# Layernorm statistics and refinement on the Vector engine: half-tile pipelining of three PSUM evacuations and a reordered shift computation, with semaphore counts rescaled

A Trainium2 kernel in raw Bass, reviewed for correctness before it was run.

## The reference

~~~python
import numpy as np
import jax
import jax.numpy as jnp
def _softmax(x, axis=-1):
    return jax.nn.softmax(x, axis=axis)
def _gelu(x):
    return jax.nn.gelu(x, approximate=True)
def _silu(x):
    return jax.nn.silu(x)
def _sigmoid(x):
    return jax.nn.sigmoid(x)
def _layernorm(x, axis=-1, eps=1e-5):
    m = jnp.mean(x, axis=axis, keepdims=True)
    v = jnp.var(x, axis=axis, keepdims=True)
    return (x - m) / jnp.sqrt(v + eps)
def _scatter_add(tgt, idx, src, axis=0):
    return tgt.at[idx].add(src)
def _segment_sum(src, seg, n):
    return jax.ops.segment_sum(src, seg, n)
kernel_name = 'mk_adj_ffn_d1_adj_256_a1fc56'
def setup_inputs(seed: int = 0):
    np.random.seed(seed)
    _w = jnp.asarray
    def _rec_inputs():
        import jax
        import jax.numpy as jnp
        _gk = jax.random.key(seed)
        x = -0.0005207 + 1.001 * jax.random.normal(jax.random.fold_in(_gk, 1), (128, 128, 256), jnp.float32)
        _a = jax.random.bernoulli(jax.random.fold_in(_gk, 2), 0.03125, (128, 128))
        _a = jnp.logical_or(_a, jnp.swapaxes(_a, -1, -2))
        _a = jnp.logical_or(_a, jnp.eye(128, dtype=bool))
        _af = _a.astype(jnp.float32)
        _af = _af * jax.random.uniform(jax.random.fold_in(_gk, 3), (128, 128), jnp.float32, 0.05, 32)
        adj = _af
        return x, adj
    x, adj = _rec_inputs()
    def _L0_gnn_setup():
        import jax, jax.numpy as jnp
        import numpy as np
        EPS_LN = 1e-05
        def _layernorm(x, g, b):
            mu = x.mean(-1, keepdims=True)
            var = ((x - mu) ** 2).mean(-1, keepdims=True)
            return (x - mu) / jnp.sqrt(var + EPS_LN) * g + b
        key = jax.random.key(seed)
        B, N, D, H = (4, 2048, 256, 4)
        hid = int(D * 2.0)
        ks = jax.random.split(key, 12)
        x = jax.random.normal(ks[0], (B, N, D), jnp.float32)
        Au = jax.random.uniform(ks[1], (N, N)) < 0.004
        A = jnp.logical_or(Au, Au.T)
        A = A.at[jnp.arange(N), jnp.arange(N)].set(False)
        Af = A.astype(jnp.float32)
        deg = Af.sum(axis=1)
        L = jnp.diag(deg) - Af
        adjacency = Af + jnp.eye(N, dtype=jnp.float32)
        s = lambda k, sh, f: jax.random.normal(k, sh, jnp.float32) * f
        sc = 1.0 / np.sqrt(D)
        Wc = s(ks[2], (D, D), sc)
        bc = jnp.zeros((D,), jnp.float32)
        Wq = s(ks[3], (D, D), sc)
        Wk = s(ks[4], (D, D), sc)
        Wv = s(ks[5], (D, D), sc)
        Wo = s(ks[6], (D, D), sc)
        bo = jnp.zeros((D,), jnp.float32)
        W1 = s(ks[7], (D, hid), sc)
        b1 = jnp.zeros((hid,), jnp.float32)
        W2 = s(ks[8], (hid, D), 1.0 / np.sqrt(hid))
        b2 = jnp.zeros((D,), jnp.float32)
        g1 = jnp.ones((D,), jnp.float32)
        be1 = jnp.zeros((D,), jnp.float32)
        g2 = jnp.ones((D,), jnp.float32)
        be2 = jnp.zeros((D,), jnp.float32)
        g3 = jnp.ones((D,), jnp.float32)
        be3 = jnp.zeros((D,), jnp.float32)
        return dict(x=x, L=L, adjacency=adjacency, Wc=Wc, bc=bc, g1=g1, be1=be1, Wq=Wq, Wk=Wk, Wv=Wv, Wo=Wo, bo=bo, g2=g2, be2=be2, W1=W1, b1=b1, W2=W2, b2=b2, g3=g3, be3=be3)
    _L0_gnn_all = _L0_gnn_setup()
    _L0_gnn_in = {k: v for k, v in _L0_gnn_all.items() if k in ('Wc', 'bc', 'g1', 'be1', 'Wq', 'Wk', 'Wv', 'Wo', 'bo', 'g2', 'be2', 'W1', 'b1', 'W2', 'b2', 'g3', 'be3', )}
    del _L0_gnn_all
    def _L0_ffn_setup():
        import jax, jax.numpy as jnp
        import numpy as np
        NUM_EXPERTS = 8
        TOP_K = 2
        B, S, D = (8, 8192, 256)
        def _moe(tokens, router_w, w1, b1, w2, b2):
            N = tokens.shape[0]
            E = router_w.shape[0]
            logits = tokens.astype(jnp.float32) @ router_w.astype(jnp.float32).T
            probs = jax.nn.softmax(logits, axis=-1)
            rw, re = jax.lax.top_k(probs, TOP_K)
            if TOP_K > 1:
                rw = rw / jnp.maximum(rw.sum(-1, keepdims=True), 1e-12)
            rw = rw.astype(tokens.dtype)
            combine = jnp.zeros((N, E), tokens.dtype).at[jnp.arange(N)[:, None], re].set(rw)
            out = tokens
            for e in range(E):
                h = jax.nn.gelu(tokens @ w1[e] + b1[e], approximate=False)
                y = h @ w2[e] + b2[e]
                out = out + combine[:, e:e + 1] * y
            return out
        key = jax.random.key(seed)
        ks = jax.random.split(key, 4)
        scale = 1.0 / np.sqrt(D).astype(np.float32)
        return {'input_embeddings': jax.random.normal(ks[0], (B, S, D), jnp.float32), 'router_w': jax.random.normal(ks[1], (NUM_EXPERTS, D), jnp.float32) * scale, 'w1': jax.random.normal(ks[2], (NUM_EXPERTS, D, D), jnp.float32) * scale, 'b1': jnp.zeros((NUM_EXPERTS, D), jnp.float32), 'w2': jax.random.normal(ks[3], (NUM_EXPERTS, D, D), jnp.float32) * scale, 'b2': jnp.zeros((NUM_EXPERTS, D), jnp.float32)}
    _L0_ffn_all = _L0_ffn_setup()
    _L0_ffn_in = {k: v for k, v in _L0_ffn_all.items() if k in ('router_w', 'w1', 'b1', 'w2', 'b2', )}
    del _L0_ffn_all
    return {
        "x": x,
        "adj": adj,
        "L0_gnn_Wc": _L0_gnn_in["Wc"],
        "L0_gnn_bc": _L0_gnn_in["bc"],
        "L0_gnn_g1": _L0_gnn_in["g1"],
        "L0_gnn_be1": _L0_gnn_in["be1"],
        "L0_gnn_Wq": _L0_gnn_in["Wq"],
        "L0_gnn_Wk": _L0_gnn_in["Wk"],
        "L0_gnn_Wv": _L0_gnn_in["Wv"],
        "L0_gnn_Wo": _L0_gnn_in["Wo"],
        "L0_gnn_bo": _L0_gnn_in["bo"],
        "L0_gnn_g2": _L0_gnn_in["g2"],
        "L0_gnn_be2": _L0_gnn_in["be2"],
        "L0_gnn_W1": _L0_gnn_in["W1"],
        "L0_gnn_b1": _L0_gnn_in["b1"],
        "L0_gnn_W2": _L0_gnn_in["W2"],
        "L0_gnn_b2": _L0_gnn_in["b2"],
        "L0_gnn_g3": _L0_gnn_in["g3"],
        "L0_gnn_be3": _L0_gnn_in["be3"],
        "L0_ffn_router_w": _L0_ffn_in["router_w"],
        "L0_ffn_w1": _L0_ffn_in["w1"],
        "L0_ffn_b1": _L0_ffn_in["b1"],
        "L0_ffn_w2": _L0_ffn_in["w2"],
        "L0_ffn_b2": _L0_ffn_in["b2"],
    }
def reference(x, adj, L0_gnn_Wc, L0_gnn_bc, L0_gnn_g1, L0_gnn_be1, L0_gnn_Wq, L0_gnn_Wk, L0_gnn_Wv, L0_gnn_Wo, L0_gnn_bo, L0_gnn_g2, L0_gnn_be2, L0_gnn_W1, L0_gnn_b1, L0_gnn_W2, L0_gnn_b2, L0_gnn_g3, L0_gnn_be3, L0_ffn_router_w, L0_ffn_w1, L0_ffn_b1, L0_ffn_w2, L0_ffn_b2):
    import jax
    import jax.numpy as jnp
    def _L0_gnn_ref(x, L, adjacency, Wc, bc, g1, be1, Wq, Wk, Wv, Wo, bo, g2, be2, W1, b1, W2, b2, g3, be3):
        import jax, jax.numpy as jnp
        import numpy as np
        EPS_LN = 1e-05
        def _layernorm(x, g, b):
            mu = x.mean(-1, keepdims=True)
            var = ((x - mu) ** 2).mean(-1, keepdims=True)
            return (x - mu) / jnp.sqrt(var + EPS_LN) * g + b
        B, N, D = x.shape
        H = 4
        hd = D // H
        eig = jnp.linalg.eigvalsh(L)
        lam_max = eig[-1] + 1e-08
        L_norm = 2.0 * L / lam_max - jnp.eye(N, dtype=L.dtype)
        xp = jnp.einsum('mn,bnf->bmf', L_norm, x)
        h = xp @ Wc + bc
        h = _layernorm(h, g1, be1)
        h = jax.nn.relu(h)
        x1 = h + x
        q = (x1 @ Wq).reshape(B, N, H, hd).transpose(0, 2, 1, 3)
        k = (x1 @ Wk).reshape(B, N, H, hd).transpose(0, 2, 1, 3)
        v = (x1 @ Wv).reshape(B, N, H, hd).transpose(0, 2, 1, 3)
        scores = jnp.einsum('bhnd,bhmd->bhnm', q, k) / np.sqrt(hd).astype(np.float32)
        scores = jnp.where(adjacency[None, None] > 0, scores, jnp.float32(-1000000000.0))
        attn = jax.nn.softmax(scores, axis=-1)
        o = jnp.einsum('bhnm,bhmd->bhnd', attn, v)
        o = o.transpose(0, 2, 1, 3).reshape(B, N, D)
        o = o @ Wo + bo
        x2 = _layernorm(x1 + o, g2, be2)
        m = jax.nn.gelu(x2 @ W1 + b1, approximate=False) @ W2 + b2
        return _layernorm(x2 + m, g3, be3)
    def _L0_ffn_ref(input_embeddings, router_w, w1, b1, w2, b2):
        import jax, jax.numpy as jnp
        import numpy as np
        NUM_EXPERTS = 8
        TOP_K = 2
        B, S, D = (8, 8192, 256)
        def _moe(tokens, router_w, w1, b1, w2, b2):
            N = tokens.shape[0]
            E = router_w.shape[0]
            logits = tokens.astype(jnp.float32) @ router_w.astype(jnp.float32).T
            probs = jax.nn.softmax(logits, axis=-1)
            rw, re = jax.lax.top_k(probs, TOP_K)
            if TOP_K > 1:
                rw = rw / jnp.maximum(rw.sum(-1, keepdims=True), 1e-12)
            rw = rw.astype(tokens.dtype)
            combine = jnp.zeros((N, E), tokens.dtype).at[jnp.arange(N)[:, None], re].set(rw)
            out = tokens
            for e in range(E):
                h = jax.nn.gelu(tokens @ w1[e] + b1[e], approximate=False)
                y = h @ w2[e] + b2[e]
                out = out + combine[:, e:e + 1] * y
            return out
        b, s, d = input_embeddings.shape
        tokens = input_embeddings.reshape(b * s, d)
        return _moe(tokens, router_w, w1, b1, w2, b2).reshape(b, s, d)
    x = x + _L0_gnn_ref(_layernorm(x, axis=-1), adj, adj, L0_gnn_Wc, L0_gnn_bc, L0_gnn_g1, L0_gnn_be1, L0_gnn_Wq, L0_gnn_Wk, L0_gnn_Wv, L0_gnn_Wo, L0_gnn_bo, L0_gnn_g2, L0_gnn_be2, L0_gnn_W1, L0_gnn_b1, L0_gnn_W2, L0_gnn_b2, L0_gnn_g3, L0_gnn_be3)
    x = x + _L0_ffn_ref(_layernorm(x, axis=-1), L0_ffn_router_w, L0_ffn_w1, L0_ffn_b1, L0_ffn_w2, L0_ffn_b2)
    return x
_drawn_inputs = setup_inputs
def setup_inputs(seed=0):
    import zlib
    import numpy as np
    out = dict(_drawn_inputs(seed))
    spreads = {'L0_gnn_bc': (0.0, 0.1),
     'L0_gnn_g1': (1.0, 0.2),
     'L0_gnn_be1': (0.0, 0.1),
     'L0_gnn_bo': (0.0, 0.1),
     'L0_gnn_g2': (1.0, 0.2),
     'L0_gnn_be2': (0.0, 0.1),
     'L0_gnn_b1': (0.0, 0.1),
     'L0_gnn_b2': (0.0, 0.1),
     'L0_gnn_g3': (1.0, 0.2),
     'L0_gnn_be3': (0.0, 0.1),
     'L0_ffn_b1': (0.0, 0.448),
     'L0_ffn_b2': (0.0, 0.306)}
    factors = {}
    for name, (base, spread) in spreads.items():
        noise = np.random.default_rng([zlib.crc32(name.encode()), seed]).standard_normal(out[name].shape)
        drawn = base * np.exp(spread * noise) if base else spread * noise
        out[name] = jnp.asarray(drawn.astype(out[name].dtype))
    for name, factor in factors.items():
        out[name] = (out[name] * factor).astype(out[name].dtype)
    return out
~~~

## The kernel before

This version passed the check below.

Parts that the change does not touch are left out, as marked.

~~~python
from contextlib import ExitStack
import concourse.bass as bass
import numpy as np
from concourse import mybir
F32 = mybir.dt.float32
F16 = mybir.dt.float16
I32 = mybir.dt.int32
U32 = mybir.dt.uint32
ALU = mybir.AluOpType
ACT = mybir.ActivationFunctionType
AX_X = mybir.AxisListType.X
ds = bass.ds
P = 128
EPS = 1e-5
WS = 64.0
SQUARINGS = 25
NORM_EVERY = 4
KEEP = 3e38
PARTS = ((0, 0), (1, 0), (0, 1))
class Group:
    def __init__(self, eng, off, reg=None, cache=None):
        self.eng, self.off, self.reg = eng, off, reg
# ... lines 23 to 41 left out
    def active(self, stop, start=0):
        return self.reg is not None or start <= self.off < stop
def own_wait(eng, over, semaphore, value):
    eng.wait_ge(over, 1)
    eng.wait_ge(semaphore, value)
# ... lines 47 to 57 left out
def build_program(nc, x, adj, Wc, bc, g1, be1, Wq, Wk, Wv, Wo, bo, g2, be2, W1, b1, W2, b2, g3, be3,
                  router_w, mw1, mb1, mw2, mb2, out):
    NB, N, D = x.shape
    H = 4
    HD = D // H
    HID = W1.shape[1]
    E = router_w.shape[0]
    TOK = NB * N
    KC = D // P
    HC = HID // P
    T = 4
    NG = NB // T
    GT = T * P
    assert N == P and KC == 2 and H == 4 and HD == 64 and T == 4
    BLK = 256
    TB = BLK // P
    PAIR = TOK + 2 * BLK
    DUMMY = E // 2 * PAIR
    ROWS = DUMMY + E * BLK
    NBLK = TOK // BLK + E
# ... lines 78 to 80 left out
    HALVES = (slice(0, T // 2), slice(T // 2, T))
    MASKED = -1e9 * float(np.sqrt(HD))
    ctx = ExitStack()
    with ctx:
        def sb(name, shape, dt=F32):
            return ctx.enter_context(nc.sbuf_tensor(name, shape, dt))
        def sem(name):
            return ctx.enter_context(nc.semaphore(name))
        slots = [nc.dram_tensor(f"choice{k}_rows", [ROWS, (ROW1, ROW2)[k]], F32, kind="Internal").ap()
                 for k in range(2)]
        partial = nc.dram_tensor("partial_sums", [ROWS, D], F32, kind="Internal").ap()
# ... lines 92 to 110 left out
        EXP_LN = 6
        A = sb("A", [P, P])
        AT = sb("AT", [P, P])
        LT = sb("LT", [P, P])
# ... lines 115 to 181 left out
        NROW = len(row_in)
        y_out = [x2[:, i // 2, (i % 2) * TB:(i % 2 + 1) * TB] for i in range(4)]
        NY = len(y_out)
        D0 = ctx.enter_context(nc.psum_tensor("D0", [P, 1024], F32))
        D1 = ctx.enter_context(nc.psum_tensor("D1", [P, 1024], F32))
        D2 = ctx.enter_context(nc.psum_tensor("D2", [P, 1024], F32))
        D3 = ctx.enter_context(nc.psum_tensor("D3", [P, 1024], F32))
# ... lines 189 to 193 left out
        EIG_DVE = 3 + SQUARINGS + SQUARINGS // NORM_EVERY
# ... lines 195 to 306 left out
        JOBS = split_jobs()
# ... lines 308 to 316 left out
        def _(sp):
            sp.dma_start(A[:, :], adj).then_inc(w_loaded[0], 16)
            for i, r in enumerate((bc, g1, be1, bo, g2, be2, b2, g3, be3)):
                sp.dma_start(rows[:, i, :], r.partition_broadcast(P)).then_inc(w_loaded[1], 16)
            sp.dma_start(w_c[:, :, :], Wc.rearrange("(c p) n -> p c n", p=P)).then_inc(w_loaded[1], 16)
            sp.dma_start(f_b1[:, :], b1.rearrange("(c p) -> p c", p=P), allow_slow_non_contiguous=True).then_inc(w_loaded[1], 16)
# ... lines 323 to 332 left out
            sp.dma_start(m_b2[:, :], mb2.rearrange("e n -> (e n)").partition_broadcast(P))\
              .then_inc(w_loaded[2], 16)
            sp.wait_ge(const_ready, 1)
            for rows_of in (*slots, partial):
                for i in range((ROWS - DUMMY) // P):
                    row = DUMMY + i * P
                    sp.dma_start(rows_of[row:row + P, :], blank[:, 0:rows_of.shape[1]]).then_inc(pad_zeroed, 16)
            def tick(u):
                g = u
# ... lines 342 to 387 left out
        def _(pool):
# ... lines 389 to 414 left out
            pool.affine_select(out=ident[:, :], in_=ident[:, :], compare_op=ALU.not_equal, fill=1.0,
                               base=0, pattern=[[-1, P]], channel_multiplier=1).then_inc(const_ready, 1)
            def add_row(dst, i):
                return pool.tensor_tensor(dst, dst, rows[:, i].unsqueeze(1).to_broadcast([P, T, D]), ALU.add)
# ... lines 419 to 423 left out
            def tick(u):
                m0, m1, m2, m3, m4 = (u.back(k) for k in range(5))
                if m3.active(NG):
                    pool.wait_ge(x2T_done, m3.n(1))
                    add_row(x2[:, m3.par()], B2).then_inc(x2b_ready, 1)
                if m2.active(NG):
                    normalise(m2, 0)
                    pool.wait_ge(x1T_done, m2.n(1))
                    add_row(x1[:, m2.par()], BO).then_inc(x1b_ready, 1)
                if m3.active(NG):
                    pool.wait_ge(xres_loaded, m3.n(1, 16))
# ... lines 435 to 437 left out
                if m4.active(NG):
                    own_wait(pool, const_ready, slot_ready, m4.n(1))
                    pool.wait_ge(r_ready, m4.n(1))
                    pool.wait_ge(weights_ready, m4.n(1))
# ... lines 442 to 448 left out
                if m3.active(NG):
                    pool.wait_ge(t_ready, m3.n(1))
                    pool.tensor_tensor(row_out[:, m3.par(), :, RES:ROW1], zb[:, :, :],
                                       row_out[:, m3.par(), :, 0:D], ALU.add).then_inc(r_ready, 1)
            pool.wait_ge(w_loaded[1], 16 * 11)
            pipeline(pool, NG, 5, tick, 6)
            for k in range(2):
                def moe_tick(u):
                    lo, hi = k * NBLK, (k + 1) * NBLK
                    b = u.back(4)
                    if b.active(hi, lo):
                        own_wait(pool, const_ready, y_ready, b.n(1))
                        for j in range(TB):
                            pool.indirect_dma_start(
# ... lines 463 to 469 left out
        def _(act):
# ... lines 471 to 477 left out
            def exps(g, jj):
                act.wait_ge(nmx_ready[jj], g.n(1))
                for i in range(8):
                    last = act.activation(prob[:, jj, i], prob[:, jj, i], ACT.Exp, bias=nmx[:, jj, i:i + 1],
                                          scale=float(1 / np.sqrt(HD)), accum_out=rsum[:, jj, i:i + 1])
                last.then_inc(exp_done[jj], 1)
            def gelus(g, half):
                act.wait_ge(f1_done[half], g.n(1))
                for i in range(2):
                    c = 2 * half + i
                    last = act.activation(hid[:, c], D3[:, i * 512:(i + 1) * 512], ACT.Gelu,
                                          bias=f_b1[:, c:c + 1], scale=1 / WS)
                last.then_inc(hid_ready[half], 1)
            def load_tables(which):
                act.add_instruction(mybir.InstLoadActFuncSet(
                    act_func_set_id=which, name=nc.get_next_instruction_name(), engine=act.engine))
            def root(g, k):
                act.wait_ge(stats_step[k], g.n(1, 2))
                act.activation(lnv[:, k], mv[:, k, :, 1], ACT.Ln, bias=eps[:, :]).then_inc(root_step[k], 1)
                act.wait_ge(root_step[k], g.n(0, 2, 1))
                act.activation(root0[:, k], lnv[:, k], ACT.Exp, scale=-0.5).then_inc(root_step[k], 1)
            def evac_p(g, jj):
                act.wait_ge(pT_done[jj], g.n(1))
                act.activation(flat(pT[:, :, :]), D2[:, :], ACT.Copy).then_inc(pT_ready[jj], 1)
            def evac_o(g, jj):
                act.wait_ge(pv_done[jj], g.n(1))
                act.activation(oT[:, :, jj * 256:(jj + 1) * 256],
                               D2[:, 0:512].rearrange("p (c n) -> p c n", c=KC), ACT.Copy)\
                   .then_inc(oT_ready[jj], 1)
            def evac(g, bank, done, dst, ready, scale):
                act.wait_ge(done, g.n(1))
                act.activation(dst, bank[:, :], ACT.Copy, scale=scale).then_inc(ready, 1)
            def whiten(g, k, dst, src, ready):
                act.wait_ge(refine_step[k], g.n(1, 4))
                for j in range(T):
                    last = act.activation(dst[:, j], src[:, j], ACT.Identity, bias=shifts[:, k, j:j + 1],
                                          scale=rstd[:, k, j:j + 1])
                    if j == T // 2 - 1 and k in white_ready:
                        last.then_inc(ready, 1)
                last.then_inc(ready, 1)
            def tick(u):
                m0, m1, m2, m3, m4 = (u.back(k) for k in range(5))
                if m4.active(NG):
                    evac(m4, D2, tT_done, flat(tT[:, :, :]), tT_ready, 1.0)
                if m3.active(NG):
                    evac(m3, D3, x2T_done, flat(x2s[:, 0]), x2hi_ready, 1.0)
                if m1.active(NG):
                    evac(m1, D0, xp_done, flat(xpT[:, :, :]), xpT_ready, 1.0)
                if m2.active(NG):
                    exps(m2, 0)
# ... lines 528 to 538 left out
                if m1.active(NG):
                    whiten(m1, 1, hb, hb, white_ready[1])
                if m2.active(NG):
                    exps(m2, 1)
                    evac_p(m2, 0)
                if m1.active(NG):
                    evac(m1, D0, x1T_done, flat(x1s[:, 0]), x1hi_ready, 1.0)
                if m2.active(NG):
                    evac_o(m2, 0)
# ... lines 548 to 551 left out
                if m3.active(NG):
                    whiten(m3, 3, zb, zb, white_ready[3])
                if m2.active(NG):
                    evac_o(m2, 1)
                if m1.active(NG):
                    evac(m1, D0, q_done, flat(qT[:, :, :]), q_ready, 1 / WS)
                if m3.active(NG):
                    root(m3, 4)
                if m0.active(NG):
                    whiten(m0, 0, x0[:, m0.par()], x_in[:, m0.par()], x0_ready)
                if m1.active(NG):
                    evac(m1, D0, k_done, flat(kT[:, :, :]), k_ready, 1 / WS)
                if m2.active(NG):
                    root(m2, 2)
                    whiten(m2, 2, yb, yb, white_ready[2])
                if m3.active(NG):
                    if m3.has(2):
                        act.wait_ge(scattered[m3.par()], m3.same(128))
                    whiten(m3, 4, row_out[:, m3.par(), :, 0:D], zb, t_ready)
                if m1.active(NG):
                    evac(m1, D0, v_done, flat(v[:, m1.par()]), v_ready, 1 / WS)
# ... lines 573 to 599 left out
        def _(dve):
# ... lines 601 to 625 left out
            pe_step()
            link(dve.tensor_copy(AT[:, :], D3[:, 0:P]))
            dve.tensor_tensor(S2[:, :], A[:, :], AT[:, :], ALU.add).then_inc(eig_dve, 1)
            link(dve.tensor_scalar(cap[:, :], A[:, :], 0.0, KEEP, ALU.is_gt, ALU.mult))
            link(dve.tensor_scalar(cap[:, :], cap[:, :], MASKED, None, ALU.add))
            pe_step()
            link(dve.reduce_max(tiny[0:1, 1:2], D3[0:1, P:2 * P], AX_X))
            dve.tensor_scalar(tiny[0:1, 2:3], tiny[0:1, 1:2], 1e-30, None, ALU.max).then_inc(eig_dve, 1)
            pe_step()
            link(dve.tensor_copy(tiny[:, 3:4], D3[:, 256:257]))
            link(dve.reciprocal(tiny[:, 4:5], tiny[:, 3:4]))
            link(dve.scalar_tensor_tensor(out=sq[:, 0], in0=ident[:, :], scalar=tiny[:, 3:4], in1=S2[:, :],
                                          op0=ALU.mult, op1=ALU.add))
            dve.tensor_scalar(sq[:, 0], sq[:, 0], tiny[:, 4:5], 0.5, ALU.mult, ALU.mult).then_inc(eig_dve, 1)
            for i in range(SQUARINGS):
# ... lines 641 to 643 left out
                if i % NORM_EVERY == NORM_EVERY - 1:
                    dve.tensor_tensor_reduce(sabs[:, :], src, ident[:, :], 1.0, 0.0, ALU.mult, ALU.add,
                                             tiny[:, 5:6]).then_inc(eig_dve, 1)
                    pe_step()
                    link(dve.reciprocal(tiny[:, 6:7], D3[:, 256:257]))
                    dve.tensor_scalar(dst, src, tiny[:, 6:7], None, ALU.mult).then_inc(eig_dve, 1)
                else:
# ... lines 651 to 658 left out
                                     tiny[:, 9:10]).then_inc(eig_dve, 1)
            pe_step()
            link(dve.tensor_copy(tiny[:, 10:12], D3[:, 256:258]))
            link(dve.reciprocal(tiny[:, 12:13], tiny[:, 11:12]))
            link(dve.scalar_tensor_tensor(out=tiny[:, 13:14], in0=tiny[:, 10:11], scalar=0.5,
                                          in1=tiny[:, 12:13], op0=ALU.mult, op1=ALU.mult))
            link(dve.tensor_scalar(tiny[:, 14:15], tiny[:, 13:14], 1e-8, 0.5, ALU.add, ALU.mult))
            link(dve.reciprocal(tiny[:, 15:16], tiny[:, 14:15]))
            dve.scalar_tensor_tensor(out=LT[:, :], in0=AT[:, :], scalar=tiny[:, 15:16], in1=ident[:, :],
                                     op0=ALU.mult, op1=ALU.subtract).then_inc(lt_ready, 1)
            def stats(g, k, src, halves=None):
                for j in range(T):
                    if halves is not None and j % 2 == 0:
                        dve.wait_ge(halves, g.n(0, 2, j // 2 + 1))
                    last = dve.bn_stats(st[:, k, j], src[:, j])
                last.then_inc(stats_step[k], 1)
                own_wait(dve, const_ready, stats_step[k], g.n(0, 2, 1))
                for j in range(T):
                    last = dve.bn_aggr(mv[:, k, j], st[:, k, j])
                last.then_inc(stats_step[k], 1)
            def refine(g, k):
                dve.wait_ge(stats_step[k], g.n(1, 2))
                dve.tensor_scalar(nh[:, k], mv[:, k, :, 1], EPS, -0.5, ALU.add, ALU.mult)
                dve.wait_ge(root_step[k], g.n(1, 2))
                dve.tensor_tensor(nt[:, k], root0[:, k], root0[:, k], ALU.mult).then_inc(refine_step[k], 1)
                dve.wait_ge(refine_step[k], g.n(0, 4, 1))
                dve.tensor_tensor(nt[:, k], nt[:, k], nh[:, k], ALU.mult).then_inc(refine_step[k], 1)
                dve.wait_ge(refine_step[k], g.n(0, 4, 2))
                dve.scalar_tensor_tensor(out=rstd[:, k], in0=nt[:, k], scalar=1.5, in1=root0[:, k],
                                         op0=ALU.add, op1=ALU.mult).then_inc(refine_step[k], 1)
                dve.wait_ge(refine_step[k], g.n(0, 4, 3))
                dve.scalar_tensor_tensor(out=shifts[:, k], in0=mv[:, k, :, 0], scalar=-1.0, in1=rstd[:, k],
                                         op0=ALU.mult, op1=ALU.mult).then_inc(refine_step[k], 1)
            def row(i):
                return rows[:, i].unsqueeze(1).to_broadcast([P, T // 2, D])
            def gain(g, buf, k, i):
                for n, half in enumerate(HALVES):
                    dve.wait_ge(white_ready[k], g.n(0, 2, n + 1))
                    dve.tensor_tensor(buf[:, half], buf[:, half], row(i), ALU.mult).then_inc(gained[k], 1)
            def add(g, dst, buf, k, addend, ready):
                for n, half in enumerate(HALVES):
                    dve.wait_ge(gained[k], g.n(0, 2, n + 1))
                    dve.tensor_tensor(dst[:, half], buf[:, half], addend(half), ALU.add).then_inc(ready, 1)
            def tiles(t):
                return t.rearrange("p (j n) -> p j n", j=T)
            def capped(g, jj):
                dve.wait_ge(sc_done[jj], g.n(1))
                dve.tensor_tensor(prob[:, jj], D1[:, :].rearrange("p (a m) -> p a m", m=P),
                                  cap[:, :].unsqueeze(1).to_broadcast([P, 8, P]), ALU.min)\
                   .then_inc(sc_capped[jj], 1)
            def maxima(g, jj):
# ... lines 710 to 714 left out
            def inverse_sums(g, jj):
                dve.wait_ge(exp_done[jj], g.n(1))
                dve.reciprocal(rinv[:, jj], rsum[:, jj]).then_inc(rinv_ready[jj], 1)
            def low(g, bank, hi_ready, parts, ready):
                dve.wait_ge(hi_ready, g.n(1))
                dve.tensor_tensor(parts[:, 1].rearrange("p a b -> p (a b)"), bank[:, :],
                                  parts[:, 0].rearrange("p a b -> p (a b)"), ALU.subtract).then_inc(ready, 1)
            def choose(g):
                dve.wait_ge(lg_done, g.n(1))
                dve.tensor_copy(lg[:, :, :], D2[:, 0:T * E].rearrange("p (j e) -> p j e", e=E))\
                   .then_inc(lg_ready, 1)
                own_wait(dve, const_ready, lg_ready, g.n(1))
                for j in range(T):
                    last = dve.max(top[:, j], lg[:, j])
                last.then_inc(top_ready, 1)
                own_wait(dve, const_ready, top_ready, g.n(1))
                for j in range(T):
                    last = dve.max_index(topi[:, j], top[:, j], lg[:, j])
# ... lines 733 to 738 left out
                for k in range(2):
                    last = dve.tensor_tensor(oneh[:, :, k], eighth[:, :].unsqueeze(1).to_broadcast([P, T, E]),
                                             topf[:, k].unsqueeze(2).to_broadcast([P, T, E]), ALU.is_equal)
                last.then_inc(oneh_ready, 1)
                dve.wait_ge(oneh_ready, g.n(1))
                for k in range(2):
                    last = dve.tensor_tensor(picked[:, :, k], oneh[:, :, k],
                                             sign[:, :].unsqueeze(1).to_broadcast([P, T, E]), ALU.mult)
                last.then_inc(picked_ready, 1)
            def place(g):
                dve.wait_ge(rank_done, g.n(1))
                dve.tensor_tensor(pos[:, :, :, :].rearrange("p j k e -> p j (k e)"),
                                  D2[:, 512:512 + T * 2 * E].rearrange("p (j e) -> p j e", j=T),
                                  count[:, :, :].rearrange("p k e -> p (k e)").unsqueeze(1)
                                  .to_broadcast([P, T, 2 * E]), ALU.add).then_inc(pos_ready, 1)
                dve.wait_ge(pos_ready, g.n(1))
                dve.tensor_tensor(sel[:, :, :, :], oneh[:, :, :, :], pos[:, :, :, :], ALU.mult).then_inc(sel_ready, 1)
# ... lines 756 to 775 left out
            def tick(u):
                m0, m1, m2, m3, m4 = (u.back(k) for k in range(5))
                if m2.active(NG):
                    capped(m2, 0)
                    maxima(m2, 0)
                if m3.active(NG):
                    low(m3, D3, x2hi_ready, x2s, x2lo_ready)
                if m4.active(NG):
                    choose(m4)
                if m2.active(NG):
                    inverse_sums(m2, 0)
                if m0.active(NG):
                    dve.wait_ge(x_loaded[m0.par()], m0.same_done(16))
                    stats(m0, 0, x_in[:, m0.par()])
                if m1.active(NG):
                    dve.wait_ge(h_done, m1.n(1))
                    dve.tensor_tensor(hb[:, :, :], tiles(D0[:, :]),
                                      rows[:, BC].unsqueeze(1).to_broadcast([P, T, D]), ALU.add)\
                       .then_inc(hb_ready, 1)
                    dve.wait_ge(hb_ready, m1.n(1))
                    stats(m1, 1, hb)
                if m4.active(NG):
                    place(m4)
                if m2.active(NG):
                    capped(m2, 1)
                if m1.active(NG):
                    refine(m1, 1)
                if m2.active(NG):
                    maxima(m2, 1)
                if m4.active(NG):
                    weigh(m4)
                if m1.active(NG):
                    gain(m1, hb, 1, G1)
                    add(m1, hb, hb, 1, lambda half: row(BE1), hb_normed)
                    for n, half in enumerate(HALVES):
                        dve.wait_ge(hb_normed, m1.n(0, 2, n + 1))
                        dve.scalar_tensor_tensor(out=x1[:, m1.par(), half], in0=hb[:, half], scalar=0.0,
                                                 in1=x0[:, m1.par(), half], op0=ALU.max, op1=ALU.add)\
                            .then_inc(x1_ready, 1)
                if m2.active(NG):
                    inverse_sums(m2, 1)
                if m3.active(NG):
                    dve.wait_ge(f2_done, m3.n(1))
                    dve.wait_ge(x2b_ready, m3.n(1))
                    if m3.has(1):
                        dve.wait_ge(r_ready, m3.n())
                    dve.tensor_tensor(zb[:, :, :], tiles(D3[:, :]), x2[:, m3.par()], ALU.add)\
                       .then_inc(zb_ready, 1)
                    dve.wait_ge(zb_ready, m3.n(1))
                    stats(m3, 3, zb)
                if m1.active(NG):
                    low(m1, D0, x1hi_ready, x1s, x1lo_ready)
                if m3.active(NG):
                    refine(m3, 3)
                if m0.active(NG):
                    refine(m0, 0)
                if m3.active(NG):
                    gain(m3, zb, 3, G3)
                    dve.wait_ge(xres_ready, m3.n(1))
                    add(m3, zb, zb, 3, lambda half: x_res[:, half], xn_ready)
                    stats(m3, 4, zb, xn_ready)
                if m2.active(NG):
                    dve.wait_ge(wo_done, m2.n(1))
                    dve.wait_ge(x1b_ready, m2.n(1))
                    dve.tensor_tensor(yb[:, :, :], tiles(D1[:, :]), x1[:, m2.par()], ALU.add)\
                       .then_inc(yb_ready, 1)
                    dve.wait_ge(yb_ready, m2.n(1))
                    stats(m2, 2, yb)
                    refine(m2, 2)
                if m3.active(NG):
                    refine(m3, 4)
                if m2.active(NG):
                    gain(m2, yb, 2, G2)
                    add(m2, x2[:, m2.par()], yb, 2, lambda half: row(BE2), x2_ready)
            dve.wait_ge(w_loaded[1], 16 * 11)
            pipeline(dve, NG, 5, tick, 6)
            dve.wait_ge(count_ready, NG)
            blocks, ends = etab[:, 0], etab[:, 1]
            link(dve.tensor_tensor(ends, count[:, :, :], start[:, :, :], ALU.subtract))
            for k in range(2):
                link(dve.tensor_tensor(blocks[:, k], ends[:, k], sign[:, :], ALU.mult))
            link(dve.tensor_tensor(start[:, :, :], count[:, :, :], below[:, :, :], ALU.add))
            link(dve.tensor_scalar(etab_i[:, 0], blocks, float(BLK - 1), None, ALU.add))
# ... lines 859 to 862 left out
            for e in range(1, E):
                link(dve.tensor_tensor(ends[:, :, e:e + 1], ends[:, :, e:e + 1], ends[:, :, e - 1:e], ALU.add))
            bi = biota[0:1, :].unsqueeze(1).to_broadcast([1, 2, NBLK])
            for k in range(2):
                link(dve.tensor_tensor(behind[:, k], biota[0:1, :].unsqueeze(2).to_broadcast([1, NBLK, E]),
                                       ends[0:1, k].unsqueeze(1).to_broadcast([1, NBLK, E]), ALU.is_ge))
            link(dve.tensor_reduce(brow[:, 0], behind, AX_X, ALU.add))
            for k in range(2):
                link(dve.tensor_tensor(behind[:, k], behind[:, k],
                                       blocks[0:1, k].unsqueeze(1).to_broadcast([1, NBLK, E]), ALU.mult))
            link(dve.tensor_reduce(brow[:, 1], behind, AX_X, ALU.add))
            flat_row = [brow[:, i].rearrange("o k b -> o (k b)") for i in range(2)]
# ... lines 875 to 889 left out
            for k in range(2):
                def moe_tick(u):
                    lo, hi = k * NBLK, (k + 1) * NBLK
                    b = u.back(1)
                    if b.active(hi, lo):
                        dve.wait_ge(mt_hi, b.n(1))
                        dve.tensor_tensor(tS[b.par()][:, 1, :, 0:BLK],
                                          D0[:, b.par() * 512:(b.par() + 1) * 512].rearrange("p (c n) -> p c n", c=KC),
                                          tS[b.par()][:, 0, :, 0:BLK], ALU.subtract).then_inc(mt_lo, 1)
                    b = u.back(2)
# ... lines 900 to 904 left out
                    if b.active(hi, lo):
# ... lines 906 to 910 left out
                        dve.scalar_tensor_tensor(
                            out=y, in0=D2[:, b.par() * 512:(b.par() + 1) * 512].rearrange("p (j n) -> p j n", j=TB),
                            scalar=1 / WS, in1=m_b2[:, ds(e * D, D)].unsqueeze(1).to_broadcast([P, TB, D]),
                            op0=ALU.mult, op1=ALU.add).then_inc(y_scaled, 1)
                        dve.wait_ge(y_scaled, b.n(1))
# ... lines 916 to 919 left out
                        for j in range(TB):
                            row = row_in[b.off % NROW][:, j]
                            last = dve.scalar_tensor_tensor(out=y[:, j], in0=y[:, j], scalar=row[:, w:w + 1],
                                                            in1=row[:, RES:ROW1], op0=ALU.mult, op1=ALU.add)
                        last.then_inc(y_ready, 1)
                    b = u
# ... lines 926 to 930 left out
        def _(pe):
            dve_n = [0]
            def dve_step():
                dve_n[0] += 1
                pe.wait_ge(eig_dve, dve_n[0])
            pe.wait_ge(const_ready, 1)
            pe.wait_ge(w_loaded[0], 16)
            pe.transpose(D3[:, 0:P], A[:, :], ident[:, :]).then_inc(eig_pe, 1)
            dve_step()
            pe.wait_ge(eig_act, 1)
            pe.transpose(D3[0:1, P:2 * P], tiny[:, 0:1], ident[:, :]).then_inc(eig_pe, 1)
            dve_step()
            pe.matmul(D3[:, 256:257], ones[0:1, :], tiny[0:1, 2:3], start=True, stop=True).then_inc(eig_pe, 1)
            dve_step()
            for i in range(SQUARINGS):
                s = sq[:, i % 2]
                pe.matmul(D2[:, (i % 2) * 512:(i % 2) * 512 + P], s, s, start=True, stop=True).then_inc(eig_pe, 1)
                dve_step()
                if i % NORM_EVERY == NORM_EVERY - 1:
                    pe.matmul(D3[:, 256:257], ones[:, :], tiny[:, 5:6], start=True, stop=True)\
                      .then_inc(eig_pe, 1)
                    dve_step()
            dve_step()
            pe.matmul(D3[:, 256:258], ones[:, :], tiny[:, 8:10], start=True, stop=True).then_inc(eig_pe, 1)
            def transposed(src, bank, g=None, halves=None):
                for j in range(T):
                    if halves is not None and j % 2 == 0:
                        pe.wait_ge(halves, g.n(0, 2, j // 2 + 1))
                    for c in range(KC):
                        last = pe.transpose(bank[:, c * GT + j * P:c * GT + (j + 1) * P],
                                            src[:, j, c * P:(c + 1) * P], ident[:, :])
                return last
            def project(bank, lhs, w, chunks):
                for j in range(T):
                    for c in range(chunks):
                        last = pe.matmul(bank[:, j * D:(j + 1) * D], lhs[:, c, j * P:(j + 1) * P], w[:, c],
                                         start=(c == 0), stop=(c == chunks - 1))
                return last
            def split_cols(bank, w, col, parts):
                for m in range(2):
                    n = 0
                    for a, b in PARTS:
                        for c in range(KC):
                            last = pe.matmul(bank[:, m * GT:(m + 1) * GT],
                                             w[:, a, c, col + m * P:col + (m + 1) * P], parts[:, b, c],
                                             start=(n == 0), stop=(n == len(PARTS) * KC - 1))
                            n += 1
                return last
            def split_rows(bank, w, parts):
                for j in range(T):
                    n = 0
                    for a, b in PARTS:
                        for c in range(KC):
                            last = pe.matmul(bank[:, j * D:(j + 1) * D], parts[:, b, c, j * P:(j + 1) * P],
                                             w[:, a, c], start=(n == 0), stop=(n == len(PARTS) * KC - 1))
                            n += 1
                return last
            def scores(g, jj):
                if jj == 0:
                    if g.has(1):
                        pe.wait_ge(yb_ready, g.n())
                    pe.wait_ge(q_ready, g.n(1))
                    pe.wait_ge(k_ready, g.n(1))
                else:
                    pe.wait_ge(sc_capped[0], g.n(1))
                q, k = qT, kT
                for j in range(2):
                    tok = slice((2 * jj + j) * P, (2 * jj + j + 1) * P)
                    for m in range(KC):
                        for r in range(2):
                            col = (r * 4 + j * 2 + m) * P
                            last = pe.matmul(D1[:, col:col + P], q[r * HD:(r + 1) * HD, m, tok],
                                             k[r * HD:(r + 1) * HD, m, tok], start=True, stop=True)
                last.then_inc(sc_done[jj], 1)
            def turn_probs(g, jj):
                pe.wait_ge(prob_ready[jj], g.n(1))
# ... lines 1007 to 1020 left out
                        col = m * 256 + j * P
                        last = pe.matmul(D2[r * HD:(r + 1) * HD, col:col + P],
                                         v[:, g.par(), 2 * jj + j, h * HD:(h + 1) * HD],
                                         pT[:, r * 4 + j * 2 + m], start=True, stop=True)
                last.then_inc(pv_done[jj], 1)
            def tick(u):
                m0, m1, m2, m3, m4 = (u.back(k) for k in range(5))
                if m2.active(NG):
                    scores(m2, 0)
                if m4.active(NG):
                    pe.wait_ge(t_ready, m4.n(1))
                    pe.wait_ge(oT_ready[1], m4.n(2) if m4.reg is not None else min(m4.off + 2, NG))
                    transposed(row_out[:, m4.par()], D2).then_inc(tT_done, 1)
                if m3.active(NG):
                    if m3.has(1):
                        pe.wait_ge(zb_ready, m3.n())
                    transposed(x2[:, m3.par()], D3, m3, x2_ready).then_inc(x2T_done, 1)
                if m1.active(NG):
                    pe.wait_ge(x0_ready, m1.n(1))
                    if m1.has(1):
                        pe.wait_ge(v_ready, m1.n())
                    for c in range(KC):
                        for j in range(T):
                            last = pe.matmul(D0[:, c * GT + j * P:c * GT + (j + 1) * P],
                                             x0[:, m1.par(), j, c * P:(c + 1) * P], LT[:, :],
                                             start=True, stop=True)
                    last.then_inc(xp_done, 1)
                if m4.active(NG):
                    pe.wait_ge(tT_ready, m4.n(1))
                    for j in range(T):
                        for c in range(KC):
# ... lines 1052 to 1054 left out
                if m3.active(NG):
                    pe.wait_ge(x2lo_ready, m3.n(1))
                    split_cols(D3, w_f1, 0, x2s).then_inc(f1_done[0], 1)
                if m1.active(NG):
                    pe.wait_ge(xpT_ready, m1.n(1))
                    project(D0, xpT, w_c, KC).then_inc(h_done, 1)
                if m3.active(NG):
                    pe.wait_ge(hid_ready[0], m3.n(1))
                    split_cols(D3, w_f1, 2 * P, x2s).then_inc(f1_done[1], 1)
                if m4.active(NG):
                    pe.wait_ge(picked_ready, m4.n(1))
# ... lines 1066 to 1078 left out
                if m3.active(NG):
                    pe.wait_ge(hid_ready[1], m3.n(1))
                    project(D3, hid, w_f2, HC).then_inc(f2_done, 1)
                if m1.active(NG):
                    transposed(x1[:, m1.par()], D0, m1, x1_ready).then_inc(x1T_done, 1)
                if m2.active(NG):
                    mix_values(m2, 0)
# ... lines 1086 to 1089 left out
                if m1.active(NG):
                    pe.wait_ge(x1lo_ready, m1.n(1))
                    split_cols(D0, w_qkv[:, 0], 0, x1s).then_inc(q_done, 1)
                if m2.active(NG):
                    pe.wait_ge(oT_ready[1], m2.n(1))
                    pe.wait_ge(sc_capped[1], m2.n(1))
                    project(D1, oT, w_o, KC).then_inc(wo_done, 1)
                if m1.active(NG):
                    pe.wait_ge(q_ready, m1.n(1))
                    split_cols(D0, w_qkv[:, 1], 0, x1s).then_inc(k_done, 1)
                if m1.active(NG):
                    pe.wait_ge(k_ready, m1.n(1))
                    split_rows(D0, w_qkv[:, 2], x1s).then_inc(v_done, 1)
            pe.wait_ge(lt_ready, 1)
            pe.wait_ge(w_loaded[1], 16 * 11)
# ... lines 1105 to 1108 left out
            ES = 2 * KC * D
# ... lines 1110 to 1156 left out
_INS = ['x', 'adj', 'L0_gnn_Wc', 'L0_gnn_bc', 'L0_gnn_g1', 'L0_gnn_be1', 'L0_gnn_Wq', 'L0_gnn_Wk', 'L0_gnn_Wv',
        'L0_gnn_Wo', 'L0_gnn_bo', 'L0_gnn_g2', 'L0_gnn_be2', 'L0_gnn_W1', 'L0_gnn_b1', 'L0_gnn_W2', 'L0_gnn_b2',
        'L0_gnn_g3', 'L0_gnn_be3', 'L0_ffn_router_w', 'L0_ffn_w1', 'L0_ffn_b1', 'L0_ffn_w2', 'L0_ffn_b2']
def kernel(**inputs):
# ... lines 1161 to 1166 left out
    for name in _INS:
        a = _np.ascontiguousarray(inputs[name])
        arrays[f"in_{name}_dram"] = a
        args.append(nc.dram_tensor(f"in_{name}_dram", a.shape, _mybir.dt.from_np(a.dtype), kind="ExternalInput").ap())
    shape = inputs['x'].shape
    args.append(nc.dram_tensor("out_0_dram", shape, _mybir.dt.float32, kind="ExternalOutput").ap())
# ... lines 1173 to 1176 left out
~~~

## The change

The change aims to shorten Vector-engine stalls around the five layernorms. The three PSUM evacuations into `hb`, `zb` and `yb` are split into two halves, so `bn_stats` on the first half need not wait for the second, and the `stats_step[k]` wait before the first `bn_aggr` counts only the first two tiles' statistics. In `refine`, the product of minus mean and `root0` is computed early in the slot between two dependent steps, and the final shift multiplies it by the same Newton factor as `rstd`, which removes one dependent wait. Semaphore targets are rescaled to the new number of increments per group.

~~~diff
--- before.py
+++ after.py
@@ -491,9 +491,9 @@
             def load_tables(which):
                 act.add_instruction(mybir.InstLoadActFuncSet(
                     act_func_set_id=which, name=nc.get_next_instruction_name(), engine=act.engine))
             def root(g, k):
-                act.wait_ge(stats_step[k], g.n(1, 2))
+                act.wait_ge(stats_step[k], g.n(1, 3))
                 act.activation(lnv[:, k], mv[:, k, :, 1], ACT.Ln, bias=eps[:, :]).then_inc(root_step[k], 1)
                 act.wait_ge(root_step[k], g.n(0, 2, 1))
                 act.activation(root0[:, k], lnv[:, k], ACT.Exp, scale=-0.5).then_inc(root_step[k], 1)
             def evac_p(g, jj):
@@ -507,9 +507,9 @@
             def evac(g, bank, done, dst, ready, scale):
                 act.wait_ge(done, g.n(1))
                 act.activation(dst, bank[:, :], ACT.Copy, scale=scale).then_inc(ready, 1)
             def whiten(g, k, dst, src, ready):
-                act.wait_ge(refine_step[k], g.n(1, 4))
+                act.wait_ge(refine_step[k], g.n(1, 5))
                 for j in range(T):
                     last = act.activation(dst[:, j], src[:, j], ACT.Identity, bias=shifts[:, k, j:j + 1],
                                           scale=rstd[:, k, j:j + 1])
                     if j == T // 2 - 1 and k in white_ready:
@@ -670,26 +670,29 @@
                 for j in range(T):
                     if halves is not None and j % 2 == 0:
                         dve.wait_ge(halves, g.n(0, 2, j // 2 + 1))
                     last = dve.bn_stats(st[:, k, j], src[:, j])
-                last.then_inc(stats_step[k], 1)
-                own_wait(dve, const_ready, stats_step[k], g.n(0, 2, 1))
+                    if j % 2 == 1:
+                        last.then_inc(stats_step[k], 1)
                 for j in range(T):
+                    if j % 2 == 0:
+                        own_wait(dve, const_ready, stats_step[k], g.n(0, 3, j // 2 + 1))
                     last = dve.bn_aggr(mv[:, k, j], st[:, k, j])
                 last.then_inc(stats_step[k], 1)
             def refine(g, k):
-                dve.wait_ge(stats_step[k], g.n(1, 2))
+                dve.wait_ge(stats_step[k], g.n(1, 3))
                 dve.tensor_scalar(nh[:, k], mv[:, k, :, 1], EPS, -0.5, ALU.add, ALU.mult)
                 dve.wait_ge(root_step[k], g.n(1, 2))
                 dve.tensor_tensor(nt[:, k], root0[:, k], root0[:, k], ALU.mult).then_inc(refine_step[k], 1)
-                dve.wait_ge(refine_step[k], g.n(0, 4, 1))
+                dve.scalar_tensor_tensor(out=shifts[:, k], in0=mv[:, k, :, 0], scalar=-1.0, in1=root0[:, k],
+                                         op0=ALU.mult, op1=ALU.mult).then_inc(refine_step[k], 1)
+                dve.wait_ge(refine_step[k], g.n(0, 5, 1))
                 dve.tensor_tensor(nt[:, k], nt[:, k], nh[:, k], ALU.mult).then_inc(refine_step[k], 1)
-                dve.wait_ge(refine_step[k], g.n(0, 4, 2))
+                dve.wait_ge(refine_step[k], g.n(0, 5, 3))
                 dve.scalar_tensor_tensor(out=rstd[:, k], in0=nt[:, k], scalar=1.5, in1=root0[:, k],
                                          op0=ALU.add, op1=ALU.mult).then_inc(refine_step[k], 1)
-                dve.wait_ge(refine_step[k], g.n(0, 4, 3))
-                dve.scalar_tensor_tensor(out=shifts[:, k], in0=mv[:, k, :, 0], scalar=-1.0, in1=rstd[:, k],
-                                         op0=ALU.mult, op1=ALU.mult).then_inc(refine_step[k], 1)
+                dve.scalar_tensor_tensor(out=shifts[:, k], in0=nt[:, k], scalar=1.5, in1=shifts[:, k],
+                                         op0=ALU.add, op1=ALU.mult).then_inc(refine_step[k], 1)
             def row(i):
                 return rows[:, i].unsqueeze(1).to_broadcast([P, T // 2, D])
             def gain(g, buf, k, i):
                 for n, half in enumerate(HALVES):
@@ -788,13 +791,12 @@
                     dve.wait_ge(x_loaded[m0.par()], m0.same_done(16))
                     stats(m0, 0, x_in[:, m0.par()])
                 if m1.active(NG):
                     dve.wait_ge(h_done, m1.n(1))
-                    dve.tensor_tensor(hb[:, :, :], tiles(D0[:, :]),
-                                      rows[:, BC].unsqueeze(1).to_broadcast([P, T, D]), ALU.add)\
-                       .then_inc(hb_ready, 1)
-                    dve.wait_ge(hb_ready, m1.n(1))
-                    stats(m1, 1, hb)
+                    for half in HALVES:
+                        dve.tensor_tensor(hb[:, half], tiles(D0[:, :])[:, half], row(BC), ALU.add)\
+                           .then_inc(hb_ready, 1)
+                    stats(m1, 1, hb, hb_ready)
                 if m4.active(NG):
                     place(m4)
                 if m2.active(NG):
                     capped(m2, 1)
@@ -818,12 +820,12 @@
                     dve.wait_ge(f2_done, m3.n(1))
                     dve.wait_ge(x2b_ready, m3.n(1))
                     if m3.has(1):
                         dve.wait_ge(r_ready, m3.n())
-                    dve.tensor_tensor(zb[:, :, :], tiles(D3[:, :]), x2[:, m3.par()], ALU.add)\
-                       .then_inc(zb_ready, 1)
-                    dve.wait_ge(zb_ready, m3.n(1))
-                    stats(m3, 3, zb)
+                    for half in HALVES:
+                        dve.tensor_tensor(zb[:, half], tiles(D3[:, :])[:, half], x2[:, m3.par(), half], ALU.add)\
+                           .then_inc(zb_ready, 1)
+                    stats(m3, 3, zb, zb_ready)
                 if m1.active(NG):
                     low(m1, D0, x1hi_ready, x1s, x1lo_ready)
                 if m3.active(NG):
                     refine(m3, 3)
@@ -836,12 +838,12 @@
                     stats(m3, 4, zb, xn_ready)
                 if m2.active(NG):
                     dve.wait_ge(wo_done, m2.n(1))
                     dve.wait_ge(x1b_ready, m2.n(1))
-                    dve.tensor_tensor(yb[:, :, :], tiles(D1[:, :]), x1[:, m2.par()], ALU.add)\
-                       .then_inc(yb_ready, 1)
-                    dve.wait_ge(yb_ready, m2.n(1))
-                    stats(m2, 2, yb)
+                    for half in HALVES:
+                        dve.tensor_tensor(yb[:, half], tiles(D1[:, :])[:, half], x1[:, m2.par(), half], ALU.add)\
+                           .then_inc(yb_ready, 1)
+                    stats(m2, 2, yb, yb_ready)
                     refine(m2, 2)
                 if m3.active(NG):
                     refine(m3, 4)
                 if m2.active(NG):
@@ -959,10 +961,10 @@
                     for c in range(KC):
                         last = pe.transpose(bank[:, c * GT + j * P:c * GT + (j + 1) * P],
                                             src[:, j, c * P:(c + 1) * P], ident[:, :])
                 return last
-            def project(bank, lhs, w, chunks):
-                for j in range(T):
+            def project(bank, lhs, w, chunks, tiles=range(T)):
+                for j in tiles:
                     for c in range(chunks):
                         last = pe.matmul(bank[:, j * D:(j + 1) * D], lhs[:, c, j * P:(j + 1) * P], w[:, c],
                                          start=(c == 0), stop=(c == chunks - 1))
                 return last
@@ -987,9 +989,9 @@
                 return last
             def scores(g, jj):
                 if jj == 0:
                     if g.has(1):
-                        pe.wait_ge(yb_ready, g.n())
+                        pe.wait_ge(yb_ready, g.n(0, 2))
                     pe.wait_ge(q_ready, g.n(1))
                     pe.wait_ge(k_ready, g.n(1))
                 else:
                     pe.wait_ge(sc_capped[0], g.n(1))
@@ -1032,9 +1034,9 @@
                     pe.wait_ge(oT_ready[1], m4.n(2) if m4.reg is not None else min(m4.off + 2, NG))
                     transposed(row_out[:, m4.par()], D2).then_inc(tT_done, 1)
                 if m3.active(NG):
                     if m3.has(1):
-                        pe.wait_ge(zb_ready, m3.n())
+                        pe.wait_ge(zb_ready, m3.n(0, 2))
                     transposed(x2[:, m3.par()], D3, m3, x2_ready).then_inc(x2T_done, 1)
                 if m1.active(NG):
                     pe.wait_ge(x0_ready, m1.n(1))
                     if m1.has(1):
~~~

## The check

The check is the build for the chip, then a run in the instruction-level simulator with its race detector on. The run must end, and the outputs must be finite and agree with the reference within bounds. The ways it can end:

A. it passes
B. a data race: two accesses to the same memory (SBUF, PSUM or DRAM) that nothing orders, a PSUM bank conflict among them
C. a semaphore race: a wait that different increments can meet, or an increment or clear that is not ordered with a wait and can change what the wait sees
D. deadlock or hang: instructions wait on each other for ever, whether the build finds the cycle, the simulator stops, or the run times out
E. NaN or inf turns up in an output or on the way
F. wrong values: finite, but they differ from the reference by more than the check allows
G. a read of memory that was never written or still holds another tile's data, or an access out of bounds
H. the build refuses the kernel: no space, an operand or instruction that the hardware rules do not allow, or a check of the builder such as low-precision accumulation
I. the chip stops the program with an error

## The review, before the run

**`stats_step[k]`.** `stats` now increments after `bn_stats` j=1 and j=3 and after the last `bn_aggr`, three per group. The own waits are `g.n(0, 3, j // 2 + 1)`, that is 3·off+1 before aggregating tiles 0 and 1, and 3·off+2 before tiles 2 and 3. `root` and `refine` both wait for `g.n(1, 3)`, which is 3·off+3. For group 7 the values are 22, 23 and 24, which agree. The increment on tile 1 covers tile 0, just as the old one on tile 3 covered tiles 0 to 2.

**`refine_step[k]`.** There are five increments: the square of `root0`, the first `shifts`, `nt*nh`, `rstd` and the final `shifts`.
- `nt*nh` waits for 5·off+1. That covers the square and the earlier, unsignalled `nh`.
- `rstd` waits for 5·off+3. That covers `nt` and also the first `shifts` (step 2), which the last instruction reads.
- The last instruction does not read `rstd`, so it needs no wait between steps 4 and 5.
- `whiten` waits for `g.n(1, 5)`, after both values are final.

The Trainium skill's VectorE page says that program order does not make a same-engine read-after-write safe. Every such pair here has a wait.

**`shifts` is now written earlier.** ACT's `whiten` of the previous group may still be reading it. The first write follows `dve.wait_ge(root_step[k], g.n(1, 2))`. ACT raises that only in `root` of this group, which follows `whiten` of the previous group in ACT's order. That `whiten` itself waited for the previous final `shifts`, so the write-after-write is ordered too.

**`root0` and `mv`.** ACT rewrites `root0` only after the next group's `bn_aggr`, which follows `refine` on DVE. DVE is also the only writer of `mv`.

**`hb_ready`, `zb_ready`, `yb_ready`.** Each now gets two increments per group.
- `stats(..., halves)` waits for 2·off+1 and 2·off+2, which match the two half writes. `stats(m3, 4, zb, xn_ready)` already worked this way.
- PE's reuse of D1 waits for `yb_ready` at `g.n(0, 2)` = 2·off, both halves of the previous group.
- PE's reuse of D3 waits for `zb_ready` at `m3.n(0, 2)`, likewise.
- D0 is next written by `transposed(x1...)`, which waits for `x1_ready`. DVE raises that long after both `hb` reads.

A leftover `g.n()` or `NG` target on these semaphores in an omitted line would be satisfied at half the groups. No visible line has one.

**PSUM.** Each half covers 512 fp32 columns, one 2 KiB bank. `h_done`, `f2_done` and `wo_done` still fire after the whole `project`, so PE writes nothing while DVE reads. The skill's PSUM page makes bank and quadrant the unit of collision, and the handover stays whole.

**Reuse of `zb`.** The `r_ready` wait for the previous group stays ahead of both half writes.

**Deadlock.** No block moves within any engine's tick. Each target is reached by increments already issued upstream.

**Shapes.** `row(BC)` is [P, 2, 256], `tiles(D0[:, :])[:, half]` is [P, 2, 256], and `x2[:, m3.par(), half]` has the same form as an existing use. The in-place `shifts` has identical input and output patterns. `project`'s new `tiles` argument defaults to all four and does not touch DVE's separate `tiles` helper.

**Numerics.** rstd = (nt+1.5)·root0 and shifts = (nt+1.5)·(−mean·root0) = −mean·rstd. The difference is rounding only.

**Counts.** Over 32 groups the maxima are 96, 160 and 64. Existing semaphores already go to 512 (`m3.n(1, 16)`).

**Least trust.** `Group.n` lies in omitted lines. The visible multipliers before were 1, 2, 4, 16 and 128, and now 3 and 5 go through the register form. A general multiply-add handles them. A shift-based form or a tight register budget would not.

A 0.88, B 0.03, C 0.02, D 0.02, E 0.01, F 0.01, G 0.01, H 0.02, I 0.00

Forecast: A.

## The result

The version passed the check.

## Which parts matter

Each of these was run through the same check:

- the change without its part at lines 511 to 677 (from `act.wait_ge(refine_step[k], g.n(1, 4))`) of the kernel before: deadlocked ("DeadlockException: Deadlock detected! / simulate(): machine quiescent with 74 timeline(s) still parked — deadlock: /   core 0 I-1193: parked on SemWait { wait: SyncWait { sync_type: semaphore, id: 164, ant_name: Some("rinv_ready0"), wait_mode: sem_ge_imm, wait_value: Some(1), wait_reg: None }, receive_overhead_ns: 35 }")
- the change without its part at lines 680 to 691 (from `dve.wait_ge(stats_step[k], g.n(1, 2))`) of the kernel before: failed with a data race ("RaceCondition: Single-core race (core 0) / READ(mv) without proper synchronization with prior op WRITE(mv) which is DVE instruction #88, but this READ is only synchronized with DVE instructions through #87. / Prior Instruction I-3843 : DVE BNStatsAggregate wait:S[stats_step0]>=1 out=[dt.float32@mv_set:[[40, 128], [1, 2]]] in=[dt.float32@st_set:[[120, 128], [1, 6]]] ")
- the change without its part at lines 792 to 825 (from `dve.tensor_tensor(hb[:, :, :], tiles(D0[:, :]),`) of the kernel before: deadlocked ("DeadlockException: Deadlock detected! / simulate(): machine quiescent with 25 timeline(s) still parked — deadlock: /   core 0 I-1211: parked on SemWait { wait: SyncWait { sync_type: semaphore, id: 179, ant_name: Some("x2T_done"), wait_mode: sem_ge_imm, wait_value: Some(2), wait_reg: None }, receive_overhead_ns: 35 }")

## Why

The version holds because each group's new number of increments was carried to every wait shown on it. Three runs with one part left out show this for `stats_step` and `zb_ready`.

**`stats_step[k]`, three per group.** `stats` signals after `bn_stats` j=1 and j=3 and after the last `bn_aggr`. `root` and `refine` wait for `g.n(1, 3)`, which is 3 for group 0.
- With the old `refine`, the wait falls to `g.n(1, 2)`, which is 2. The second increment now comes from `bn_stats` j=3, before any `bn_aggr`, so `nh` may read `mv` too early.
- That run failed with `READ(mv)` "only synchronized with DVE instructions through #87", against the write #88. The writer waits on `stats_step0` at 1 = 3·0+0+1, so it is the `bn_aggr` of group 0, j=0.
- With the old `stats` and old `whiten`, only two increments come per group. In DVE's order, `stats(m0, 0, ...)` gives 2, and then `refine(m0, 0)` waits for 3. Only DVE raises this semaphore, in its next `stats`, which lies behind that wait.
- That run deadlocked. The printed waiter is on `rinv_ready0` at 1. `inverse_sums` on DVE raises it, first for a group two ticks behind, so it comes after the stuck `refine`. Naming `refine` as the root is read from the code; only one of the 74 parked timelines is printed.

**`zb_ready`, two per group.** PE waits for `m3.n(0, 2)` before it overwrites D3.
- With the old evacuations of `hb` and `zb`, one increment comes per group. For group 1, PE stands at `zb_ready` >= 2, ahead of `transposed(...).then_inc(x2T_done, 1)`.
- The second increment would come from DVE's group 1 `zb` write. That write lies behind `low(m3, D3, x2hi_ready, ...)` and `f2_done`, and both need that transpose.
- The run deadlocked with a waiter on `x2T_done` at 2, which fits.

**`refine_step[k]`, five per group.** The order is square, early `shifts`, `nt*nh`, `rstd`, final `shifts`. `rstd` waits for `g.n(0, 5, 3)`, so the early `shifts` and the product are done when the last two instructions read them. The final `shifts` no longer reads `rstd`. A target of 2 would leave the `nt*nh` result uncovered (not run). `whiten` waits for all five; a target of 4 per group would let it start before the final `shifts` (not run alone).

**Early write of `shifts`.** It could overwrite a value that ACT still reads for the previous group. It stands after `dve.wait_ge(root_step[k], g.n(1, 2))`, and ACT raises that in this group's `root`, after the previous group's `whiten`. Moving it above that wait would also let it read `root0` before ACT has written it for this group (not run).

**Numerics.** Both forms give −mean·root0·(nt+1.5); only the rounding differs, and the full run agreed with the reference.

**Not settled.** The `yb` split, its wait in `scores` and `root`'s new target were not left out on their own. Nothing shown measures whether the change is faster.

## On a chip

No chip run or timing is shown. By the Trainium skill's VectorE page, each Vector instruction pays a fixed cost, larger when it reads PSUM, so the three evacuations now pay it six times per group. Whether the earlier start of `bn_stats` and the shorter `refine` outweigh that is open.

## The review in hindsight

The forecast was right. The deciding step was counting each semaphore's increments against all its waiters on every engine: "`root` and `refine` both wait for `g.n(1, 3)`, which is 3·off+3". The runs with the old `refine` and the old `stats` failed at this count, one by a race and one by a deadlock. The same holds for "PE's reuse of D3 waits for `zb_ready` at `m3.n(0, 2)`", which the third run turned into a deadlock.

The doubt about `Group.n` with multipliers 3 and 5 was closed by the pass. One remark names the danger of a target left too low ("satisfied at half the groups"). The opposite mismatch, a raised target with too few increments, falls under the review's Deadlock paragraph; it is what two of the runs hit, and both hung.

## What to carry to other kernels

When one signal per trip becomes several, recount every wait on that semaphore, on all engines, for at least the first two trips. A target left at the old count can be met by an earlier step and can give a race, as with `mv`. A target raised without the extra increments gives a deadlock where the missing increment lies behind the wait, and the reported waiter may stand on another semaphore further down, as `rinv_ready0` did.
